# A change to a kernel

A Trainium2 kernel in Tile. Each change is traced through the code before it is run; then its result is given, and at the end why.

## The inputs

The reference program's inputs, by name, type and shape:

~~~text
x: float32 [8, 64, 64, 96]
L0_conv_in_proj_w: float32 [384, 96]
L0_conv_conv_w: float32 [192, 1, 3, 3]
L0_conv_conv_b: float32 [192]
L0_conv_x_proj_w: float32 [4, 38, 192]
L0_conv_dt_projs_w: float32 [4, 192, 6]
L0_conv_dt_projs_b: float32 [4, 192]
L0_conv_A_logs: float32 [768, 16]
L0_conv_Ds: float32 [768]
L0_conv_norm_g: float32 [192]
L0_conv_norm_b: float32 [192]
L0_conv_out_proj_w: float32 [96, 192]
L1_conv_in_proj_w: float32 [96, 384]
L1_conv_conv_w: float32 [192, 1, 3, 3]
L1_conv_conv_b: float32 [192]
L1_conv_x_proj_w: float32 [192, 38]
L1_conv_dt_proj_w: float32 [6, 192]
L1_conv_dt_proj_b: float32 [192]
L1_conv_A_log: float32 [192, 16]
L1_conv_D_skip: float32 [192]
L1_conv_out_proj_w: float32 [192, 96]
L1_conv_ln_g: float32 [192]
L1_conv_ln_b: float32 [192]
~~~

## The kernel

This version passes the check below. Parts that the changes do not touch are left out, as marked.

~~~python
import math
from contextlib import ExitStack, contextmanager
import concourse.bass as bass
import concourse.tile as tile
from concourse import mybir
from concourse._compat import with_exitstack
F32 = mybir.dt.float32
AF = mybir.ActivationFunctionType
ALU = mybir.AluOpType
PSUM = bass.MemoryType.PSUM
LATE = "in0", "in1", "cw0", "cw1", "cb0", "cb1", "spread", "pick"
NB, HH, WW, C = 8, 64, 64, 96
L = HH * WW
NH = 2
D = NH * C
N, R, K = 16, 6, 4
T = 1024
NT = L // T
MM = 512
SUB = T // MM
P = 128
Q = 4
GC = 32
GS = P // GC
# ... lines 25 to 31 stand in the diff
SETS = 4
AHEAD_BC = 4
PER = NG * NS
HEAD = 160
HN = K * HEAD
HEADS = HEAD, 40, 24, 16
OFFSETS = [2 * sum(HEADS[:i]) for i in range(len(HEADS))]
BLOCK = 2 * sum(HEADS)
HT = 2 * BLOCK
# ... lines 41 to 44 left out
def two_ss2d_layers(ctx: ExitStack, tc: tile.TileContext, t: dict, out: bass.AP):
    nc = tc.nc
    const = ctx.enter_context(tc.tile_pool(name="const", bufs=1))
    keep = ctx.enter_context(tc.tile_pool(name="keep", bufs=1))
    dram = ctx.enter_context(tc.tile_pool(name="dram", bufs=1, space=bass.MemoryType.DRAM))
    small = ctx.enter_context(tc.tile_pool(name="small", bufs=2))
    psum = psum_y = None
    @contextmanager
    def rotating(sums=2):
        nonlocal psum, psum_y
        with (
            tc.tile_pool(name="psum", bufs=2, space=PSUM) as psum,
            tc.tile_pool(name="psum_y", bufs=sums, space=PSUM) as psum_y,
# ... lines 58 to 93 left out
    for l in range(2):
        taps.append(const.tile([C + 1, NH, 9, C], F32, name=f"taps{l}"))
        nc.gpsimd.memset(taps[l][C:], 0.0)
        with tc.tile_pool(name="setup", bufs=1) as pool:
# ... lines 98 to 131 left out
            nc.tensor.matmul(got[name][:C, 0:1], w["group"], src, start=True, stop=True)
# ... lines 133 to 137 left out
        def tiny(out, src, func=AF.Identity, **more):
# ... lines 139 to 161 left out
        stages, got = group_norm_stages(st, bank)
        nc.scalar.preload_act_table_set("natural_log_exp_and_others")
        for stage in stages:
# ... lines 165 to 168 left out
    def padded(pool, name, first=True, rows=HH + 2):
# ... lines 170 to 193 left out
        def by_pe(r):
            ps = bank("ps_cv")
            for tap in range(9):
                nc.tensor.matmul(
                    ps[:C, :],
                    w[f"tap{l}"][:, tap, :],
                    tap_of(xn, r, step, tap),
                    start=tap == 0,
                    stop=tap == 8,
                )
            bias = w[f"cb{l}"][:, 0:1]
            at = slice(r * WW, (r + step) * WW)
            nc.scalar.activation(xc[:, 0, at], ps[:C, :], AF.Silu, bias=bias)
# ... lines 207 to 259 left out
        rows = T // WW
# ... lines 261 to 276 left out
        rows = T // WW
        at = xn[:, 1 + i * rows : 1 + (i + 1) * rows, 1 : 1 + WW]
        src = grid(x1T[:, i * T : (i + 1) * T])
        nc.vector.tensor_scalar(at, src, norm[0], norm[1], ALU.subtract, ALU.mult)
    def conv_second(x1T, st, xc, staged=None):
        with (
            tc.tile_pool(name="conv", bufs=1) as pool,
            tc.tile_pool(name="pmm", bufs=4, space=PSUM) as pmm,
            tc.tile_pool(name="ptap", bufs=1, space=PSUM) as ptap,
        ):
            bank = lambda name: pmm.tile([P, MM], F32, tag="mm", name=name)
# ... lines 288 to 303 left out
    def local(ap, by_column, start, n):
        if not by_column:
            return ap[:, start : start + n]
        cols = ap.rearrange("p (a b) -> p b a", b=T // HH)
        return cols[:, start // HH : (start + n) // HH, :]
# ... lines 309 to 311 left out
        far, far_col = xc_far[b]
        nc.sync.dma_start(far[:, h, at], v)
        rows = slice(at.start // WW, at.stop // WW)
# ... lines 315 to 320 left out
        t0 = unit["t0"]
        unit["u"] = upool.tile([C, NH, T], F32, name="u")
        src = xc_far[b][unit["column"]]
        nc.sync.dma_start(unit["u"], src[:, :, t0 : t0 + T])
    def skip_term(unit, h, y):
        t0 = unit["t0"]
        nc.scalar.mul(y[:, h, t0 : t0 + T], unit["u"][:, h, :], w["dsum0"][:, h : h + 1])
    def like(ap, by_column):
        return ap.rearrange("p (a b) -> p a b", b=HH) if by_column else ap
    def scan_parts(b):
        units, jobs, sets = [], [], []
        for k in range(K):
            order = range(NT) if k < 2 else range(NT - 1, -1, -1)
            for nth, i in enumerate(order):
# ... lines 335 to 337 left out
                for h in range(NH):
                    jobs.append(dict(unit=unit, h=h))
                    for g in range(NG):
                        group = dict(unit=unit, job=jobs[-1], h=h, g=g)
                        sets += [
                            dict(unit=unit, group=group, i=i, first=h == g == i == 0)
                            for i in range(NS)
                        ]
        if b >= 1:
            unit, more_jobs, more = short_parts(b - 1)
            units, jobs, sets = units + [unit], jobs + more_jobs, sets + more
        x_dbl = [dram.tile([2 * ROWS, L], F32, name=f"x_dbl{c}", bufs=2) for c in "rc"]
        return units, jobs, sets, x_dbl
    def short_parts(b):
        unit = dict(short=True, nth=None, n=HT, b=b)
        jobs, sets = [], []
        for h in range(NH):
            jobs.append(dict(unit=unit, h=h))
            for g in range(NG):
                group = dict(unit=unit, job=jobs[-1], h=h, g=g)
                sets.append(dict(unit=unit, group=group, i=0, first=False))
        return unit, jobs, sets
    def scan_rows(b, y, parts, plan, rows, beside):
# ... lines 361 to 366 stand in the diff
            tc.tile_pool(name="pacc", bufs=1, space=PSUM) as pacc,
            tc.tile_pool(name="pmisc", bufs=1, space=PSUM) as pmisc,
        ):
            units, jobs, sets, x_dbl = parts
            total = len(sets)
# ... lines 372 to 378 stand in the diff
                for n in range(-AHEAD, max(total + 4, max(plan, default=0) + 1)):
                    at = lambda i: sets[n + i] if 0 <= n + i < total else None
                    m, j = divmod(n + 1, PER)
                    if j == 0 and 0 <= m < len(jobs):
                        stages = []
                        if m + 2 < len(jobs):
                            prepare = short_ready if jobs[m + 2]["unit"]["short"] else ready_by_time
                            stages += prepare(x_dbl, jobs[m + 2], arena, pmisc)
                            unit = jobs[m + 2]["unit"]
                            if not unit["short"] and unit["k"] == 0:
                                h = jobs[m + 2]["h"]
                                stages.append((14, lambda u=unit, h=h: skip_term(u, h, y)))
                        if m // NH + 2 < len(units):
                            unit = units[m // NH + 2]
                            if m % NH == 0 and not unit["short"]:
                                stages.append((6, lambda u=unit: load_u(b, u)))
# ... lines 395 to 413 stand in the diff
                    read_out(at(-1), work)
                    early(at(2), work)
                    late = (n + 1) % NS == 0
                    if not late:
                        collect(at(-3), y, pacc)
                    for stage in plan.pop(n, []):
                        stage()
                    if late:
# ... lines 422 to 425 left out
    def place(i, k):
        start = k // 2 * BLOCK + OFFSETS[i] + k % 2 * HEADS[i]
        return slice(start, start + HEADS[i])
    def head_of(i, k):
        return slice(0, HEADS[i]) if k < 2 else slice(HEAD - HEADS[i], HEAD)
    def extend(ap):
        pairs = ap.rearrange("p (d a) -> p d a", d=2)
        for i in range(1, NS):
            for d in range(2):
                src = pairs[:, d, : 2 * HEAD].rearrange("p (k a) -> p k a", a=HEAD)
                dst = blocks(ap, i)[:, d, :].rearrange("p (k a) -> p k a", a=HEADS[i])
                nc.scalar.copy(dst, src[:, :, head_of(i, 2 * d)])
    def load_channels(rep, src):
        for s in range(GS):
            nc.sync.dma_start(rep[GC * s : GC * (s + 1)], src)
    def load_states(rep, src):
        for s in range(GS):
# ... lines 443 to 457 stand in the diff
    def replicate(s, x_dbl, loads):
        if s and s["group"]["h"] == 0 and s["group"]["g"] == 0 and not s["unit"]["short"]:
# ... lines 460 to 466 stand in the diff
    def replicate_short(s, c, loads):
        if s and s["unit"]["short"] and s["group"]["h"] == 0 and s["group"]["g"] == 0:
            unit = s["unit"]
            rep = loads.tile([P, T], F32, tag="bc_rep", name=f"{c}_rep", bufs=ring(s))
            unit[c, 0] = rep[:, :HT]
            at = R if c == "b" else R + N
# ... lines 473 to 478 stand in the diff
        src = x_dbl[k % 2][k // 2 * ROWS :, t0 : t0 + T]
        nc.sync.dma_start(unit["x_dbl"][: R + 1, :], src[: R + 1, :])
    def projection(x_dbl, unit, piece, pmisc):
        k, t0, col = unit["k"], unit["t0"], unit["column"]
        kept = x_dbl[k % 2]
        def product(s):
            at = slice(s * MM, (s + 1) * MM)
            unit["ps"] = pmisc.tile([P, MM], F32, tag="mm", name="ps_proj0")
            for hh in range(NH):
                nc.tensor.matmul(
                    unit["ps"][: 2 * ROWS, :],
                    w["wx0"][:, k % 2, hh, :],
                    local(unit["u"][:, hh, :], col, s * MM, MM),
# ... lines 492 to 494 left out
        def take(s):
            if s == 0:
                unit["x_dbl"] = piece.tile([2 * ROWS, T], F32, name="x_dbl0")
            nc.scalar.activation(
                unit["x_dbl"][:, s * MM : (s + 1) * MM],
                unit["ps"][: 2 * ROWS, :],
                AF.Identity,
                bias=w["one_rows"],
            )
            if s == SUB - 1:
                nc.sync.dma_start(kept[:, t0 : t0 + T], unit["x_dbl"])
        if k >= 2:
            return [(6, lambda: low_rows(x_dbl, unit, piece))]
        return [
            (2, lambda: product(0)),
            (3, lambda: take(0)),
            (3, lambda: product(1)),
            (4, lambda: take(1)),
# ... lines 513 to 528 stand in the diff
        halves = [slice(s * MM, (s + 1) * MM) for s in range(SUB)]
        def argument(s):
            job["ps"] = pmisc.tile([P, MM], F32, tag="mm", name="ps_dt0")
            nc.tensor.matmul(
                job["ps"][:C, :],
                w["dtw0"][:, k, h * C : (h + 1) * C],
                unit["x_dbl"][: R + 1, halves[s]],
                start=True,
                stop=True,
            )
        def parts(s):
            if s == 0:
                job["dt"] = piece.tile([C, T], F32, name="dt0")
                job["z"] = piece.tile([C, T], F32, name="z0")
            nc.scalar.activation(job["dt"][:, halves[s]], job["ps"][:C, :], AF.Relu)
            nc.scalar.activation(job["z"][:, halves[s]], job["ps"][:C, :], AF.Abs)
        def exponential():
            nc.scalar.activation(job["z"], job["z"], AF.Exp, scale=-1.0)
        def logarithm():
            job["ln"] = piece.tile([C, T], F32, name="ln0")
            nc.scalar.activation(job["ln"], job["z"], AF.Ln, bias=1.0)
        def rounded():
            job["dtu"] = piece.tile([C, T], F32, name="dtu0")
            nc.scalar.activation(job["dtu"], job["z"], AF.Identity, bias=1.0)
        def rounding():
            nc.scalar.activation(job["dtu"], job["dtu"], AF.Identity, bias=1.0, scale=-1.0)
        def sums():
            z, ln = job["z"], job["ln"]
            nc.vector.tensor_tensor(z, z, job["dtu"], ALU.add)
            nc.vector.tensor_tensor(ln, ln, z, ALU.add)
            nc.vector.tensor_tensor(ln, ln, job["dt"], ALU.add)
            job["dt"] = ln
        return [
            (0, lambda: argument(0)),
            (1, lambda: parts(0)),
            (1, lambda: argument(1)),
            (2, lambda: parts(1)),
            (3, exponential),
            (4, rounded),
            (5, rounding),
            (6, logarithm),
            (10, sums),
            (13, lambda: take_product(job)),
            (15, lambda: store_deltas(job)),
        ]
    def ready_by_time(x_dbl, job, arena, pmisc):
        unit, h = job["unit"], job["h"]
# ... lines 576 to 581 left out
        def argument(s):
            ps = pmisc.tile([P, MM], F32, tag="mm", name="ps_dt0")
            job["ps"] = ps[:, : BLOCKS * C].rearrange("p (j c) -> p j c", c=C)
            for j in range(BLOCKS):
                at = (s * BLOCKS + j) * P
                nc.tensor.matmul(
                    job["ps"][:, j, :],
                    unit["x_dbl"][: R + 1, at : at + P],
                    w["dtw0"][:, k, h * C : (h + 1) * C],
                    start=True,
                    stop=True,
                )
        def parts(s):
            if s == 0:
                job["z"], job["relu"] = term(0), term(1)
            nc.scalar.activation(of(s, "relu"), job["ps"], AF.Relu)
            nc.scalar.activation(of(s, "z"), job["ps"], AF.Abs)
        def exponential():
            nc.scalar.activation(job["z"], job["z"], AF.Exp, scale=-1.0)
        def rounded():
            job["e"] = term(2)
            nc.scalar.activation(job["e"], job["z"], AF.Identity, bias=1.0)
        def rounding():
            nc.scalar.activation(job["e"], job["e"], AF.Identity, bias=1.0, scale=-1.0)
        def logarithm():
# ... lines 607 to 610 left out
        def total(s):
            job["ps"] = pmisc.tile([P, MM], F32, tag="mm", name="ps_sp0")
            for j in range(BLOCKS):
                for i, name in enumerate(("z", "e", "ln", "relu")):
                    nc.tensor.matmul(
                        job["ps"][:C, j * P : (j + 1) * P],
                        job[name][:, s * BLOCKS + j, :],
                        w["whole_eye"],
                        is_transpose=True,
                        start=i == 0,
                        stop=i == 3,
# ... lines 622 to 647 stand in the diff
        def product(s):
            unit["ps"] = pmisc.tile([P, MM], F32, tag="mm", name="ps_short")
            at = halves[s]
            for hh in range(NH):
                nc.tensor.matmul(
                    unit["ps"][: R + 2 * N, : at.stop - at.start],
# ... lines 654 to 658 left out
        def take(s):
            if s == 0:
                unit["x_dbl"] = piece.tile([2 * ROWS, T], F32, name="x_dbl0")
            at, m = halves[s], R + 2 * N
            nc.scalar.copy(unit["x_dbl"][:m, at], unit["ps"][:m, : at.stop - at.start])
            if s == 1:
                unit["far"] = dram.tile([m, HT], F32, name="x_dbl1_short", bufs=2)
                nc.sync.dma_start(unit["far"], unit["x_dbl"][:m, :HT])
# ... lines 667 to 672 left out
    def short_ready(x_dbl, job, arena, pmisc):
        unit, h = job["unit"], job["h"]
        halves = [slice(d * BLOCK, (d + 1) * BLOCK) for d in range(2)]
        def bank(s, name):
            job["ps"] = pmisc.tile([P, MM], F32, tag="mm", name=name)
# ... lines 678 to 681 left out
        def argument(s):
            job["v"] = bank(s, "ps_dt1")
            lhs = w["dtw1"][:, 0, h * C : (h + 1) * C]
            nc.tensor.matmul(job["v"], lhs, unit["x_dbl"][:R, halves[s]], start=True, stop=True)
        def parts(s):
            if s == 0:
                job["dt"], job["z"] = tile_of("dt0"), tile_of("z0")
            bias = w["dtb1"][:, 0, h : h + 1]
            nc.scalar.activation(job["dt"][:, halves[s]], job["v"], AF.Relu, bias=bias)
            nc.scalar.activation(job["z"][:, halves[s]], job["v"], AF.Abs, bias=bias)
# ... lines 692 to 694 left out
            job["dtu"] = tile_of("dtu0")
# ... lines 696 to 703 left out
        def total(s):
            job["v"] = bank(s, "ps_sp1")
            for i, term in enumerate(("z", "dtu", "ln", "dt")):
                nc.tensor.matmul(
                    job["v"],
                    w["eye"],
                    job[term][:, halves[s]],
                    start=i == 0,
                    stop=i == 3,
                )
        def delta(s):
            nc.scalar.copy(job["ln"][:, halves[s]], job["v"])
        def product():
            nc.gpsimd.tensor_tensor(job["dtu"], job["ln"], xs[unit["b"]][:, h, :], ALU.mult)
# ... lines 718 to 723 left out
                job["cum"] = tile_of("dt0")
# ... lines 725 to 728 left out
        def lowest():
            extend(job["cum"])
            last = small.tile([C, NS * K], F32, name="last_short")
            for i in range(NS):
                for d in range(2):
# ... lines 734 to 737 left out
                    nc.scalar.activation(
# ... lines 739 to 741 left out
                        scale=w["least1"][:, h, i : i + 1],
# ... lines 743 to 746 left out
        def store():
# ... lines 748 to 752 left out
            for c in ("dt", "dtu", "cum"):
                job[f"{c}_far"] = dram.tile([C, HT], F32, name=f"{c}_short", bufs=3)
                nc.sync.dma_start(job[f"{c}_far"], job[c])
        return [
            (1, lambda: argument(0)),
            (2, lambda: parts(0)),
            (2, lambda: argument(1)),
            (3, lambda: parts(1)),
            (3, exponential),
            (4, logarithm),
            (4, rounded),
            (5, rounding),
            (6, lambda: total(0)),
            (7, lambda: delta(0)),
            (7, lambda: total(1)),
            (8, lambda: delta(1)),
            (8, lambda: running(1)),
            (8, lambda: again(0)),
            (9, product),
            (9, lambda: running(0)),
            (10, lowest),
            (11, store),
# ... lines 775 to 784 stand in the diff
            for i in range(NS):
                rate = w["a1"][:, column(s) + i :][:, :1]
                src = blocks(s["group"]["dt"], i)
                nc.scalar.activation(blocks(s["decay"], i), src, AF.Exp, scale=rate)
            return
        rate = s["unit"]["k"] * (D // GC * NS) + column(s)
        rate = w["a0"][:, rate : rate + 1]
        nc.scalar.activation(s["decay"], s["group"]["dt"], AF.Exp, scale=rate)
    def gate(s):
        if s and s["unit"]["short"]:
            for i in range(NS):
                rate = w["a1_half"][:, column(s) + i :][:, :1]
                cum = blocks(s["group"]["cum"], i)
                nc.scalar.activation(cum, cum, AF.Tanh, bias=half_log, scale=rate)
    def drive(s, short, pdrive):
        if s and s["i"] == 0 and s["unit"]["short"] == short:
            s["group"]["drive"] = pdrive.tile([P, T], F32, name="drive")[:, : s["unit"]["n"]]
            nc.scalar.copy(s["group"]["drive"], s["group"]["dtu"])
    def early(s, work):
        if s and by_gpsimd(s):
            s["buf"] = work.tile([P, T], F32, name="set", bufs=SETS)[:, : s["unit"]["n"]]
            b = s["unit"]["b", s["i"]]
            nc.gpsimd.tensor_tensor(s["buf"], s["group"]["dtu"], b, ALU.mult)
# ... lines 808 to 818 stand in the diff
                buf, s["group"]["cum"], 1.0, buf, ALU.add, ALU.mult
            )
            for d in (slice(0, BLOCK), slice(HT - 1, BLOCK - 1, -1)):
                nc.vector.tensor_tensor_scan(
                    buf[:, d], s["decay"][:, d], buf[:, d], 0.0, ALU.mult, ALU.add
                )
            return
        s["last"] = state[:, column(s) : column(s) + 1]
# ... lines 827 to 833 stand in the diff
        )
    def keep_state(s):
        if s and not s["unit"]["short"] and s["unit"]["nth"] < NT - 1:
            nc.scalar.copy(s["last"], s["buf"][:, edge(s["unit"])])
    def read_out(s, work):
        if s:
            s["out"] = work.tile([P, T], F32, name="out", bufs=4)[:, : s["unit"]["n"]]
            nc.gpsimd.tensor_tensor(s["out"], s["buf"], s["unit"]["c", s["i"]], ALU.mult)
    def collect(s, y, pacc):
        if not s:
            return
        unit, group = s["unit"], s["group"]
        h, g = group["h"], group["g"]
        if s["i"] == 0:
            group["acc"] = pacc.tile([P, MM], F32, name="acc0")
        if unit["short"]:
            for k in range(K):
                for i in range(NS):
                    nc.tensor.matmul(
                        group["acc"][GC * k : GC * (k + 1), head_of(i, k)],
# ... lines 854 to 857 left out
                        skip_group_check=True,
# ... lines 859 to 861 left out
        parts = [(group["acc"][GC * a : GC * (a + 1), :n], a * n) for a in range(Q)]
# ... lines 863 to 872 left out
        for acc, at in parts:
# ... lines 874 to 884 left out
        unit, h, g = s["unit"], s["group"]["h"], s["group"]["g"]
# ... lines 886 to 902 left out
    def conv_beside(plan, pmisc, pool, edged, l, src, far, norm, starts, ends=None):
        rows = MM // WW
# ... lines 905 to 922 left out
                job["ps"] = pmisc.tile([P, MM], F32, tag="mm", name="ps_conv")
# ... lines 924 to 939 left out
        def store(job, c, h):
# ... lines 941 to 951 left out
            full, part = divmod(HEAD, HH)
            at = slice(c * rows, (c + 1) * rows)
            dst = segment(1)[:, : full * HH].rearrange("p (a b) -> p a b", b=HH)
            nc.scalar.copy(dst[:, :, at], by_col[:, :full, :])
            dst = segment(3)[:, part:].rearrange("p (a b) -> p a b", b=HH)
# ... lines 957 to 962 left out
        for c in range(L // MM):
            put(max(starts[2 * c][0] - 8, -1), load, c)
            put(max(starts[2 * c][0] - 4, 1), normalize, c)
            for h in range(NH):
                job = {}
                step, counts, wait = starts[2 * c + h]
                first = 0
                for n in counts:
                    put(step, products, job, c, h, first, n)
                    first += n
                    step += 1
                assert first == 9
                put(step, curve, job)
                put(step + wait, product, job)
                put(step + wait + 1, store, job, c, h)
        if ends is not None:
            for h in range(NH):
                put(step + wait + 2 + h, extend, ends[:, h, :])
    def windows(first, n, b):
        found = []
# ... lines 983 to 997 stand in the diff
            plan = {}
            edged = pool.tile([C + 1, MM // WW + 2, WW + 2], F32, name="edged")
            nc.gpsimd.memset(edged[:C], 0.0)
            nc.gpsimd.memset(edged[C:], 1.0)
            if b >= 1:
                xc1_far[b - 1] = dram.tile([C, NH, L], F32, name="xc1_far", bufs=2)
                xs[b - 1] = pool.tile([C, NH, HT], F32, name="x_short")
                conv_beside(
                    plan, pmisc, pool, edged, 1, x1[b - 1], xc1_far[b - 1], norm1[b - 1],
                    windows(0, 16, b), xs[b - 1],
                )
            if b + 1 < NB:
                far_maps(b + 1)
                conv_beside(
                    plan, pmisc, pool, edged, 0, t["x"][b + 1], b + 1, norm0[b + 1],
# ... lines 1013 to 1016 left out
    def states_rep(x_dbl, n, piece):
        far = dram.tile(list(x_dbl.shape), F32, name="x_dbl1_far")
        nc.sync.dma_start(far, x_dbl)
        reps = []
        for c, at in (("b", R), ("c", R + N)):
            reps.append(piece.tile([P, NS, n], F32, name=f"{c}_rep1"))
# ... lines 1023 to 1025 left out
    def segments(ap):
        by_col = ap.rearrange("p (a b) -> p b a", b=WW)
        full, part = divmod(HEAD, HH)
# ... lines 1029 to 1036 left out
    def scan_last(b, xc):
        unit, jobs, sets = short_parts(b)
        unit["ring"] = 4
        with (
            tc.tile_pool(name="piece", bufs=1) as piece,
            tc.tile_pool(name="loads", bufs=2) as loads,
            tc.tile_pool(name="work", bufs=2) as work,
        ):
            xs[b] = piece.tile([C, NH, HT], F32, name="x_short")
            for h in range(NH):
                for k, at, src in segments(xc[:, h, :]):
                    dst = xs[b][:, h, place(0, k)][:, at]
                    nc.vector.tensor_copy(shaped(dst, src), src)
                extend(xs[b][:, h, :])
            with tc.tile_pool(name="pmisc", bufs=4, space=PSUM) as pmisc:
                for _, stage in short_projection(None, unit, piece, pmisc):
                    stage()
                arena = piece.tile([P, 4 * T], F32, name="arena")
                for job in jobs:
                    for _, stage in short_ready(None, job, arena, pmisc):
                        stage()
                for h in range(NH):
                    for i in range(NT):
                        at = xc[:, h, i * T : (i + 1) * T]
                        nc.vector.tensor_scalar(
                            at, at, w["dsum1"][:, h : h + 1], None, ALU.mult
                        )
            with (
                tc.tile_pool(name="pslot", bufs=2, space=PSUM) as pslot,
                tc.tile_pool(name="pdrive", bufs=1, space=PSUM) as pdrive,
                tc.tile_pool(name="pacc", bufs=2, space=PSUM) as pacc,
                tc.manual_schedule(),
            ):
# ... lines 1070 to 1079 stand in the diff
                    collect(at(-2), xc, pacc)
                    add_sums(at(-3), xc)
    def add_sums(s, y):
        if not s:
            return
        h, g = s["group"]["h"], s["group"]["g"]
        for k, at, dst in segments(y[GC * g : GC * (g + 1), h, :]):
            part = shaped(s["group"]["acc"][GC * k : GC * (k + 1), at], dst)
            nc.vector.scalar_tensor_tensor(dst, part, 0.5, dst, ALU.mult, ALU.add)
    def scan_phase(l, xc, y):
        with tc.tile_pool(name="piece", bufs=1) as piece, tc.tile_pool(
            name="work", bufs=NS
        ) as work:
            load_late(piece, "spread")
            jobs = []
            for k in range(K):
                order = range(NT) if k < 2 else range(NT - 1, -1, -1)
                for nth, i in enumerate(order):
                    for h in range(NH):
                        jobs.append(dict(k=k, nth=nth, t0=i * T, h=h))
# ... lines 1100 to 1107 left out
    def prepare(l, xc, jobs, n, states, piece):
        job = jobs[n]
        k, nth, t0, h = job["k"], job["nth"], job["t0"], job["h"]
        first, last = nth == 0, nth == NT - 1
# ... lines 1112 to 1116 left out
                states["cum"] = piece.tile([C, NH], F32, name="cstate")
# ... lines 1118 to 1120 left out
            ps = psum.tile([P, T], F32, tag="ps", name="ps_proj")
# ... lines 1122 to 1130 left out
            x_dbl = piece.tile([m, T], F32, name="x_dbl", bufs=1)
# ... lines 1132 to 1136 left out
        ps = psum.tile([P, T], F32, tag="ps", name="ps_dt")
# ... lines 1138 to 1147 left out
        dtu = piece.tile([C, T], F32, name="dtu")
# ... lines 1149 to 1153 left out
        nc.scalar.activation(z, z, AF.Exp, scale=-1.0)
# ... lines 1155 to 1157 left out
        nc.scalar.activation(z, ln, AF.Exp, scale=-1.0)
# ... lines 1159 to 1169 left out
            cum = piece.tile([C, T], F32, name="cum")
# ... lines 1171 to 1182 left out
    def ordered(ap, job):
        return ap[:, ::-1] if job["backward"] else ap
# ... lines 1185 to 1187 left out
        rep = psum.tile([P, T], F32, tag="ps", name="ps_rep")
# ... lines 1189 to 1198 left out
        col = (job["h"] * NG + g) * NS
        rates = [w[f"a{l}"][:, job["kw"] * (D // GC * NS) + col + i :][:, :1] for i in range(NS)]
        decay, hidden = ([work.tile([P, T], F32, name=x) for _ in range(NS)] for x in "dh")
        rep = spread(job["dt"], g)
        for i in range(NS):
            nc.scalar.activation(decay[i], rep, AF.Exp, scale=rates[i])
        rep = spread(job["cum"], g)
        for i in range(NS):
            nc.scalar.activation(hidden[i], rep, AF.Sigmoid, bias=log_eps, scale=rates[i])
        rep = spread(job["dtu"], g)
# ... lines 1209 to 1234 left out
    def out_phase(*streams, plan=None, brief=None):
        with (
            tc.tile_pool(name="final", bufs=1) as pool,
            tc.tile_pool(name="pmm", bufs=2, space=PSUM) as pmm,
            tc.tile_pool(name="pvar", bufs=2, space=PSUM) as pvar,
            tc.tile_pool(name="pz", bufs=2, space=PSUM) as pz,
            tc.tile_pool(name="prow", bufs=1, space=PSUM) as prow,
# ... lines 1242 to 1266 left out
                ps = pmm.tile([P, MM], F32, tag="mm", name="ps_zb")
# ... lines 1268 to 1382 left out
    def finish_second(norm, y, chunk, dst):
        def done(i, ps, x):
            nc.vector.tensor_tensor(x, ps, x, ALU.add)
            return lambda: nc.scalar.dma_start(dst[:, i * MM : (i + 1) * MM], x)
# ... lines 1387 to 1395 left out
    def first_norm(b, bank):
        st = stats_tile()
        with tc.tile_pool(name="stats", bufs=2) as pool:
            for i in range(L // MM):
                piece = pool.tile([C, MM], F32, name="x_st")
                nc.sync.dma_start(piece, t["x"][b][:, i * MM : (i + 1) * MM])
                chunk_stats(st, i, piece)
        return group_norm(st, bank)
    def first_deltas(b, load, pool, bank):
# ... lines 1405 to 1412 stand in the diff
        with tc.tile_pool(name="pfirst", bufs=2, space=PSUM) as pfirst:
            bank = lambda name: pfirst.tile([P, MM], F32, tag="mm", name=name)
            with tc.tile_pool(name="map0", bufs=1, side="right") as pool0:
                xc = pool0.tile([C, NH, L], F32, name="xc0")
                with tc.tile_pool(name="first", bufs=1) as pool:
                    norm0[0] = conv_first(t["x"][0], xc, pool, bank)
                def load(unit):
                    unit["u"] = upool.tile([C, NH, T], F32, name="u")
                    t0 = unit["t0"]
                    nc.sync.dma_start(unit["u"], xc[:, :, t0 : t0 + T])
                with tc.tile_pool(name="before", bufs=1) as pool:
                    parts, stages = first_deltas(0, load, pool, pfirst)
                    for stage in stages:
                        stage()
                    far_maps(0)
                    for h in range(NH):
                        for i in range(NT):
                            at = slice(i * T, (i + 1) * T)
# ... lines 1431 to 1440 left out
    def short_sum(b, pool, brief, put):
        y1 = pool.tile([C, NH, L], F32, tag="map", name="y1")
        ys = brief.tile([C, NH, HN], F32, name="ys")
        rows = T // WW
        full, part = divmod(HEAD, HH)
# ... lines 1446 to 1472 left out
        def load_sums(h, g):
            dst = ys[GC * g : GC * (g + 1), h, :].rearrange("c (k a) -> c k a", a=HEAD)
# ... lines 1475 to 1488 left out
    def planner():
        plan = {}
        def put(step, stage, *args):
            plan.setdefault(step, []).append(lambda: stage(*args))
        return plan, put
    def between(b, y):
        st = stats_tile()
        with (
            tc.tile_pool(name="before", bufs=1, side="right") as before,
            tc.tile_pool(name="xs", bufs=1) as xpool,
            tc.tile_pool(name="behind", bufs=1) as pool,
        ):
            plan, put = planner()
            streams = [finish_first(b, y, st, xpool)]
            if b >= 1:
                streams.append(second_of(b - 1, pool, before, xpool, put))
            found = {}
            def beside(pmm):
# ... lines 1507 to 1514 stand in the diff
                put(24, nc.scalar.preload_act_table_set, "natural_log_exp_and_others")
                for step, stage in zip((17, 18, 19, 20, 21, 24), stages, strict=True):
                    put(step, stage)
                if b + 2 < NB:
                    ahead = stats_tile()
                    pieces = []
                    def piece(i):
                        pieces.append(before.tile([C, MM], F32, name="x_st", bufs=3))
# ... lines 1523 to 1526 left out
                    stages, found[0] = group_norm_stages(ahead, bank)
                    for step, stage in zip((13, 14, 15, 16, 17, 18), stages, strict=True):
                        put(step, stage)
                return plan
            out_phase(*streams, plan=beside, brief=before)
            for kind, norm, image in ((1, norm1, b), (0, norm0, b + 2)):
                if kind in found:
                    norm[image] = tuple(found[kind][x] for x in ("gm", "r", "shift"))
        return found["parts"]
    def finish(b, y):
        st = stats_tile()
        found = {}
        with tc.tile_pool(name="x1T", bufs=1, side="right") as pool1:
            x1T = pool1.tile([C, L], F32, name="x1T")
            with (
                tc.tile_pool(name="maps", bufs=1) as maps,
                tc.tile_pool(name="last", bufs=1, side="right") as last,
            ):
                late_conv(1, last)
                xn = padded(last, "xn1")
                with tc.tile_pool(name="behind", bufs=1) as pool:
# ... lines 1548 to 1558 left out
                        bank = lambda name: pmm.tile([P, MM], F32, tag="mm", name=name)
# ... lines 1560 to 1572 left out
    def general_second(b):
        with tc.tile_pool(name="x1T", bufs=1) as pool1:
# ... lines 1575 to 1583 left out
            for h in range(NH):
                nc.vector.tensor_scalar(
                    y[:, h, :], xc[:, h, :], w["dsum1"][:, h : h + 1], None, ALU.mult
# ... lines 1587 to 1590 left out
    w["least1"] = const.tile([C, NH, NS], F32, name="least1")
    with tc.tile_pool(name="setup", bufs=1) as pool:
        rates = pool.tile([C, NH, N], F32, name="rates")
        nc.sync.dma_start(rates, t["a1_rows"])
        nc.scalar.activation(rates, rates, AF.Exp)
        by_set = rates.rearrange("p h (i s) -> p h i s", s=GS)
        nc.vector.tensor_reduce(w["least1"], by_set, mybir.AxisListType.X, ALU.min)
    worst = const.tile([C, 1], F32, name="worst")
# ... lines 1599 to 1604 stand in the diff
            for b in range(NB):
                y = keep.tile([C, NH, L], F32, name="map")
                with (
                    tc.tile_pool(name="rows", bufs=1) as rows,
                    tc.tile_pool(name="beside", bufs=1) as pool,
                ):
                    scan_rows(b, y, parts, beside(b, pool), rows, pool)
                if b + 1 < NB:
                    parts = between(b, y)
    finish(NB - 1, y)
    with rotating():
        ps = psum.tile([P, T], F32, tag="ps", name="ps_flag")
        nc.tensor.matmul(ps[:1, :C], worst, w["eye"], start=True, stop=True)
# ... lines 1618 to 1694 left out
~~~

## The check

Each version is built for the chip and then run in the instruction-level simulator with its race detector on. The run must end, and the outputs must be finite and agree with the reference within bounds. A version can fail by a data race, a semaphore race, a deadlock, NaN or inf, wrong values, a read of memory that it has not written, or a refusal by the build. The simulator fills memory that was never written with NaN and refuses most reads of bytes that still belong to an earlier tile. Tile gives a tile its slot at its first write; tiles of one tag take their slots in the order in which the code first writes them, while other ready work may be reordered; a deadlock over slots is found when the kernel is built.

## Change 1, to the kernel above

~~~diff
--- before.py
+++ after.py
@@ -25,7 +25,12 @@
 NG = C // GC
 NS = N // GS
 BLOCKS = MM // P
-HALF = 2 * (T // P) * C
+HALF = T // 2
+RB = P // 2
+NR = HALF // RB
+PARTS = 4
+BY_PE = 1
+RING = 2 * NS
 ROWS = R + 1 + 2 * N
 PE_ROWS = 40
 AHEAD = 5
@@ -361,6 +366,7 @@
         with (
             tc.tile_pool(name="loads", bufs=2, side="right") as loads,
             tc.tile_pool(name="piece", bufs=1) as piece,
+            tc.tile_pool(name="diagonals", bufs=1) as diagonals,
             tc.tile_pool(name="work", bufs=2) as work,
             tc.tile_pool(name="pslot", bufs=2, space=PSUM) as pslot,
             tc.tile_pool(name="pdrive", bufs=1, space=PSUM) as pdrive,
@@ -372,7 +378,7 @@
             plan = plan(pmisc)
             with tc.manual_schedule():
                 state = None
-                arena = piece.tile([P, 4 * T], F32, name="arena")
+                arena = piece.tile([P, 5 * T], F32, name="arena")
                 plan.setdefault(-1, []).insert(0, lambda: low_rows(x_dbl, units[1], rows))
                 for h in range(NH):
                     plan.setdefault(h, []).append(lambda h=h: skip_term(units[0], h, y))
@@ -395,19 +401,29 @@
                             if m % NH == 1:
                                 project = short_projection if unit["short"] else projection
                                 stages += project(x_dbl, unit, rows, pmisc)
+                        if m + 1 < len(jobs) and m > 0 and not jobs[m + 1]["unit"]["short"]:
+                            first = 8 + m % NH if m + 2 < K * NT * NH or len(jobs) == K * NT * NH else 4
+                            steps = (first, first + 1, first + 1, first + 2)
+                            stages += zip(steps, turning(jobs[m + 1], pmisc))
                         for step, stage in stages:
                             plan.setdefault(n + step, []).append(stage)
-                    fetch(at(AHEAD), False, loads)
-                    fetch(at(2), True, loads)
+                    fetch(at(AHEAD), ("dt",), False, loads)
+                    fetch(at(AHEAD - 1), ("dtu",), False, loads)
+                    fetch(at(2), ("dt", "dtu", "cum"), True, loads)
                     replicate(at(AHEAD_BC), x_dbl, loads)
+                    spread_diagonal(at(2 * PER), x_dbl)
+                    head = sets[0] if n == -AHEAD else at(2 * NS - 1)
+                    load_diagonal(head, range(1), diagonals)
+                    load_diagonal(at(NS - 1), range(1, PARTS), diagonals)
                     replicate_short(at(AHEAD_BC), "b", loads)
                     replicate_short(at(AHEAD_BC - 1), "c", loads)
                     if at(0) and at(0)["unit"]["nth"] == 0 and at(0)["first"]:
                         state = piece.tile([P, D // GC * NS], F32, name="state0", bufs=2)
                     advance_set(at(0), state, work)
                     keep_state(at(-1))
-                    fill(at(1), pslot)
-                    drive(at(2), False, pdrive)
+                    product_by_pe(at(1), pslot)
+                    fill(at(1), pslot, work)
+                    drive(at(1), False, pdrive)
                     drive(at(1), True, pdrive)
                     release(at(-4), y, beside)
                     gate(at(1))
@@ -443,15 +459,15 @@
             part = src[s : s + 1].broadcast_to([GC, *src.shape[1:]])
             nc.sync.dma_start(rep[GC * s : GC * (s + 1)], part)
     def ring(s):
-        return s["unit"].get("ring", 2 * NS + 1)
-    def fetch(s, short, loads):
+        return s["unit"].get("ring", RING)
+    def fetch(s, names, short, loads):
         if s and s["i"] == 0 and s["unit"]["short"] == short:
             group, n = s["group"], s["unit"]["n"]
-            for c in ("dt", "dtu", "cum") if short else ("dt", "dtu"):
-                if c == "cum":
-                    rep = loads.tile([P, T], F32, tag="bc_rep", name="cum_rep", bufs=ring(s))
+            for c in names:
+                if short and c != "dt":
+                    rep = loads.tile([P, T], F32, tag="bc_rep", name=f"{c}_rep", bufs=ring(s))
                 else:
-                    rep = loads.tile([P, T], F32, name=f"{c}_rep")
+                    rep = loads.tile([P, T], F32, name=f"{c}_rep", bufs=2 if c == "dt" else 1)
                 group[c] = rep[:, :n]
                 src = group["job"][f"{c}_far"][GC * group["g"] :, :][:GC, :]
                 load_channels(group[c], src)
@@ -460,7 +476,9 @@
             unit = s["unit"]
             rows = x_dbl[unit["k"] % 2][unit["k"] // 2 * ROWS :, unit["t0"] : unit["t0"] + T]
             for c, at in (("b", R + 1), ("c", R + 1 + N)):
-                rep = loads.tile([P, T], F32, tag="bc_rep", name=f"{c}_rep", bufs=2 * NS + 1)
+                if c == "b" and by_pe(s):
+                    continue
+                rep = loads.tile([P, T], F32, tag="bc_rep", name=f"{c}_rep", bufs=RING)
                 src = rows[at + GS * s["i"] :, :][:GS, :]
                 load_states(rep, src)
                 unit[c, s["i"]] = rep
@@ -473,6 +491,66 @@
             for i in range(NS):
                 src = blocks(unit["far"][at + GS * i :, :][:GS, :], i)
                 load_states(blocks(unit[c, 0], i), src)
+    def spread_diagonal(s, x_dbl):
+        if not s or s["unit"]["short"] or not s["first"]:
+            return
+        unit = s["unit"]
+        far = unit["diagonal"] = diagonal_far[(unit["k"] * NT + unit["nth"]) % 2]
+        whole = far[:]
+        dst = bass.AP(
+            tensor=whole.tensor,
+            offset=whole.offset,
+            ap=[[NR * GS * RB + 1, RB], [GS * RB, NR], [RB, GS], [P // 2 * NR * GS * RB, 2]],
+        )
+        row = unit["k"] // 2 * ROWS + R + 1 + GS * BY_PE
+        src = x_dbl[unit["k"] % 2][row : row + GS, unit["t0"] : unit["t0"] + T]
+        nc.sync.dma_start(dst, src.rearrange("s (h b r) -> r b s h", h=2, b=NR))
+    def load_diagonal(s, parts, diagonals):
+        if not s or s["unit"]["short"] or not s["first"]:
+            return
+        n = NR // PARTS
+        for i in parts:
+            part = diagonals.tile([P, n, GS, RB], F32, name="diagonal", bufs=PARTS + 1)
+            nc.sync.dma_start(part, s["unit"]["diagonal"][:, i * n : (i + 1) * n])
+            s["unit"]["diagonal", i] = part
+    def product_by_pe(s, pslot):
+        if not s or not by_pe(s):
+            return
+        group, n = s["group"], NR // PARTS
+        s["drive"] = pslot.tile([P, T], F32, name="decay")
+        turned, at = group["job"]["turned"], slice(GC * group["g"], GC * (group["g"] + 1))
+        for b in range(NR):
+            for i in range(GS):
+                for h in range(2):
+                    rows = slice(RB * h, RB * (h + 1))
+                    start = HALF * h + RB * b
+                    nc.tensor.matmul(
+                        s["drive"][GC * i : GC * (i + 1), start : start + RB],
+                        turned[rows, b, at],
+                        s["unit"]["diagonal", b // n][rows, b % n, i, :],
+                        start=True,
+                        stop=True,
+                        skip_group_check=True,
+                    )
+    def turning(job, pmisc):
+        def turn(s):
+            if s == 0:
+                job["turned"] = upool.tile([P, NR, C], F32, name="turned")
+            ps = pmisc.tile([P, MM], F32, tag="mm", name="ps_turn")
+            job["v"] = ps[:, : NR // 2 * C].rearrange("p (b c) -> p b c", c=C)
+            src = job["dtu"].rearrange("c (b q) -> c b q", b=NR)
+            for b in range(NR // 2):
+                nc.tensor.matmul(
+                    job["v"][:, b, :],
+                    src[:, s * (NR // 2) + b, :],
+                    w["eye"],
+                    is_transpose=True,
+                    start=True,
+                    stop=True,
+                )
+        def take(s):
+            nc.scalar.copy(job["turned"][:, s * (NR // 2) : (s + 1) * (NR // 2), :], job["v"])
+        return [lambda: turn(0), lambda: take(0), lambda: turn(1), lambda: take(1)]
     def low_rows(x_dbl, unit, piece):
         k, t0 = unit["k"], unit["t0"]
         unit["x_dbl"] = piece.tile([2 * ROWS, T], F32, name="x_dbl0")
@@ -513,16 +591,23 @@
         ]
     def take_product(job):
         col = job["unit"]["column"]
-        nc.gpsimd.tensor_tensor(
-            like(job["dtu"], col),
-            like(job["dt"], col),
-            local(job["unit"]["u"][:, job["h"], :], col, 0, T),
-            ALU.mult,
-        )
+        u = local(job["unit"]["u"][:, job["h"], :], col, 0, T)
+        if col:
+            u = u.rearrange("c (h b) r -> c h b r", h=2)
+        else:
+            u = in_turn(u)
+        nc.gpsimd.tensor_tensor(turned_view(job["dtu"]), in_turn(job["dt"]), u, ALU.mult)
+    def in_turn(ap):
+        return ap.rearrange("c (h b r) -> c h b r", h=2, b=NR)
+    def turned_view(ap):
+        return ap.rearrange("c (b h r) -> c h b r", h=2, b=NR)
     def store_deltas(job):
         for c in ("dt", "dtu"):
-            job[f"{c}_far"] = dram.tile([C, T], F32, name=f"{c}_far", bufs=3)
-            nc.sync.dma_start(job[f"{c}_far"], job[c])
+            far = job[f"{c}_far"] = dram.tile([C, T], F32, name=f"{c}_far", bufs=3)
+            if c == "dt":
+                nc.sync.dma_start(far, job[c])
+            else:
+                nc.sync.dma_start(in_turn(far), turned_view(job[c]))
     def ready_first(x_dbl, job, piece, pmisc):
         unit, h = job["unit"], job["h"]
         k, t0, col = unit["k"], unit["t0"], unit["column"]
@@ -622,26 +707,27 @@
                     )
         def delta(s):
             if s == 0:
-                job["dt"] = arena[:C, 3 * T :]
+                job["dt"] = arena[:C, 3 * T : 4 * T]
             nc.scalar.copy(job["dt"][:, s * MM : (s + 1) * MM], job["ps"][:C, :])
         def product():
-            job["dtu"] = arena[:C, HALF : HALF + T]
+            job["dtu"] = arena[:C, 4 * T :]
             take_product(job)
+        late = 1 - h
         return [
-            (0, lambda: argument(0)),
-            (1, lambda: parts(0)),
-            (1, lambda: argument(1)),
-            (2, lambda: parts(1)),
-            (3, exponential),
-            (5, rounded),
-            (6, rounding),
-            (7 if h == 0 else 6, logarithm),
-            (10, lambda: total(0)),
-            (11, lambda: delta(0)),
-            (11, lambda: total(1)),
-            (12, lambda: delta(1)),
-            (13, product),
-            (14, lambda: store_deltas(job)),
+            (late, lambda: argument(0)),
+            (1 + late, lambda: parts(0)),
+            (1 + late, lambda: argument(1)),
+            (2 + late, lambda: parts(1)),
+            (3 + late, exponential),
+            (4 + late, rounded),
+            (5 + late, rounding),
+            (6 + late, logarithm),
+            (11 - late, lambda: total(0)),
+            (12 - late, lambda: delta(0)),
+            (12 - late, lambda: total(1)),
+            (13 - late, lambda: delta(1)),
+            (14 - late, product),
+            (15 - late, lambda: store_deltas(job)),
         ]
     def short_projection(x_dbl, unit, piece, pmisc):
         halves = [slice(d * BLOCK, (d + 1) * BLOCK) for d in range(2)]
@@ -775,10 +861,18 @@
         ]
     def column(s):
         return (s["group"]["h"] * NG + s["group"]["g"]) * NS + s["i"]
+    def by_pe(s):
+        return s["i"] == BY_PE and not s["unit"]["short"]
     def by_gpsimd(s):
-        return s["i"] == NS - 1
-    def fill(s, pslot):
+        return s["i"] == 0 and s["group"]["g"] != 1 and not s["unit"]["short"]
+    def fill(s, pslot, work):
         if not s:
+            return
+        if by_pe(s):
+            s["decay"] = work.tile([P, T], F32, name="decay_far", bufs=1)
+            rate = s["unit"]["k"] * (D // GC * NS) + column(s)
+            rate = w["a0"][:, rate : rate + 1]
+            nc.scalar.activation(s["decay"], s["group"]["dt"], AF.Exp, scale=rate)
             return
         s["decay"] = pslot.tile([P, T], F32, name="decay")[:, : s["unit"]["n"]]
         if s["unit"]["short"]:
@@ -808,11 +902,15 @@
     def advance_set(s, state, work):
         if not s:
             return
-        unit = s["unit"]
+        unit, source = s["unit"], s.get("buf")
         if not by_gpsimd(s):
             s["buf"] = work.tile([P, T], F32, name="set", bufs=SETS)[:, : unit["n"]]
-            b = unit["b", s["i"]]
-            nc.vector.tensor_tensor(s["buf"], s["group"]["drive"], b, ALU.mult)
+            if by_pe(s):
+                source = s["drive"]
+            else:
+                b = unit["b", s["i"]]
+                nc.vector.tensor_tensor(s["buf"], s["group"]["drive"], b, ALU.mult)
+                source = s["buf"]
         if unit["short"]:
             buf = s["buf"]
             nc.vector.scalar_tensor_tensor(
@@ -827,7 +925,7 @@
         nc.vector.tensor_tensor_scan(
             ordered(s["buf"], unit),
             ordered(s["decay"], unit),
-            ordered(s["buf"], unit),
+            ordered(source, unit),
             0.0 if unit["nth"] == 0 else s["last"],
             ALU.mult,
             ALU.add,
@@ -983,15 +1081,11 @@
         last = K * NT * NH - (0 if b >= 1 else NH)
         for m in range(first, first + n):
             at = m * PER - 1
-            unit = m // NH + 2
-            projects = m % NH == 1 and (unit < K // 2 * NT or b >= 1 and unit == K * NT)
             assert m < last
             if b >= 1 and m + NH >= K * NT * NH:
                 found.append((at + 10, (3, 3, 3), 1))
-            elif projects:
-                found.append((at + 5, (3, 3, 3), 1))
             else:
-                found.append((at + 3, (3, 2, 2, 2), 2))
+                found.append((at + 3 + m % NH, (3, 3, 3), 1))
         return found
     def beside(b, pool):
         def make(pmisc):
@@ -1070,10 +1164,10 @@
                 for n in range(-4, len(sets) + 4):
                     at = lambda i: sets[n + i] if 0 <= n + i < len(sets) else None
                     replicate_short(at(AHEAD_BC), "b", loads)
-                    fetch(at(2), True, loads)
+                    fetch(at(2), ("dt", "dtu", "cum"), True, loads)
                     replicate_short(at(AHEAD_BC - 1), "c", loads)
                     advance_set(at(0), None, work)
-                    fill(at(1), pslot)
+                    fill(at(1), pslot, None)
                     drive(at(1), True, pdrive)
                     gate(at(1))
                     read_out(at(-1), work)
@@ -1405,8 +1499,10 @@
         units, jobs, sets, x_dbl = parts = scan_parts(b)
         stages = [(0, lambda i=i: load(units[i])) for i in range(2)]
         stages += projection(x_dbl, units[0], pool, bank)
+        stages.append((0, lambda: spread_diagonal(sets[0], x_dbl)))
         for job in jobs[:NH]:
             stages += ready_first(x_dbl, job, pool, bank)
+            stages += [(0, stage) for stage in turning(job, bank)]
         stages += projection(x_dbl, units[1], pool, bank)
         return parts, [stage for _, stage in stages]
     def begin():
@@ -1507,8 +1603,10 @@
                 bank = lambda name: pmm.tile([P, MM], F32, tag="mm", name=name)
                 load = lambda unit: load_u(b + 1, unit)
                 found["parts"], stages = first_deltas(b + 1, load, before, pmm)
-                steps = (0, 0) + (1, 2, 2, 3) + (4, 5, 5, 6, 6, 7, 7, 6, 8, 9, 9)
-                steps += (8, 9, 9, 10, 10, 11, 12, 14, 15, 16, 16) + (11, 12, 12, 13)
+                steps = (0, 0) + (1, 2, 2, 3) + (4,) + (4, 5, 5, 6, 6, 7, 7, 6, 8, 9, 9)
+                steps += (11, 12, 12, 13)
+                steps += (8, 9, 9, 10, 10, 11, 12, 14, 15, 16, 16) + (18, 19, 19, 20)
+                steps += (11, 12, 12, 13)
                 for step, stage in zip(steps, stages, strict=True):
                     put(step, stage)
                 stages, found[1] = group_norm_stages(st, bank)
@@ -1599,6 +1697,12 @@
     nc.vector.memset(worst, 2.0 * GONE)
     x1 = dram.tile([NB, C, L], F32, name="x1")
     xc_far, xc1_far, ys_far, xs, norm0, norm1 = ({} for _ in range(6))
+    diagonal_far = [dram.tile([P, NR, GS, RB], F32, name=f"diagonal{i}") for i in range(2)]
+    with tc.tile_pool(name="setup", bufs=1) as pool:
+        zero = pool.tile([P, NR, GS, RB], F32, name="zero")
+        nc.gpsimd.memset(zero, 0.0)
+        for far in diagonal_far:
+            nc.sync.dma_start(far, zero)
     with tc.tile_pool(name="u", bufs=2) as upool:
         parts = begin()
         with tc.manual_schedule():
~~~

### Trace

1. Hunks in diff order.
   - Constants: `HALF`=512, `RB`=64, `NR`=8, `PARTS`=4, `RING`=8. A `diagonals` SBUF pool is added and the arena grows to 5T.
   - Main loop: `fetch` is split (dt at 5, dtu at 4), `spread_diagonal`, two `load_diagonal` calls, `product_by_pe` and `turning` are added, and `drive` moves to at(1).
   - Ring: bc_rep falls from 9 to 8 slots, short dtu joins that tag, and long dtu_rep has one slot.
   - `replicate` skips b for i=1. dtu is stored in turned order. `ready_by_time` steps move.
   - `fill`/`advance_set`: i=1 uses SBUF decay and a PSUM product. `by_gpsimd` becomes i=0, g≠1.
   - Windows, `scan_last` calls, `first_deltas` stages and steps, and two zeroed DRAM tiles change.

2. Diagonal geometry. In `spread_diagonal`, element (r,b,s,h) goes to r·2049+b·256+s·64+h·131072, which is row 64h+r, column (b,s,r). The largest index is 129087+1792+192+131072=262143, the last of 128·2048 elements. The source `"s (h b r) -> r b s h"` gives time 512h+64b+r. Off-diagonal bytes come from `nc.sync.dma_start(far, zero)`. There are 4096 four-byte descriptors over 16 engines, far below 65,535 each. Whether the builder objects to the strided last dim is not printed.

3. Product layout. `turned_view` places time 512h+64b+r at b·128+64h+r, so the transpose of block b puts it in partition 64h+r. The matmul gives dtu·B at column `HALF * h + RB * b`, the same time. For a column unit, `local` is [C,16,64], and `(h b)` splits 16 into 2·8. `store_deltas` undoes the order for DRAM. Values agree.

4. Can the two row tiles collide? The Trainium skill's PSUM page says writes from different row tiles of one tiling mode into one bank × quadrant raise an error. Rows 0-63 write columns 0-511 and rows 64-127 write 512-1023, which are separate 2 KiB banks. Each product has start=True and nothing accumulates, so bit clearing is harmless.

5. Operands. For i=1 the scan reads SBUF `decay_far` and PSUM `s["drive"]`, hence one PSUM tensor. GpSimd's `early` reads dtu and b from SBUF. PSUM in the scan phase is pslot 4 banks, pdrive 2, pacc 1, pmisc 1, a total of 8, as the product borrows the "decay" name.

6. Diagonal timing, unit start S. The spread is at n=S-24. The projection of a unit u≥2 with k < 2 is planned at n=24u-37=S-37, and its store is near S-33. Unit 0 is spread in `first_deltas`; unit 1 at n=0 after its projection. Part 0 loads at S-7 (n=-5 for unit 0), parts 1..3 at S-3. The old unit's last product is set S-3, issued at n=S-4. Five slots hold four old parts plus one new. `diagonal_far[u % 2]` was last read at S-51. The next image's unit 0 takes index 0 while unit 15 used 1.

7. Groups. dtu_rep with one slot is written at S-4 and read by `early` at S-2 and `drive` at S-1; the next load is at n=S. pdrive is rewritten after `advance_set` for i=3 in the same step. dt_rep with two slots reloads at S+3, after the last fill at S+2.

8. bc_rep, long units. Seven tiles per unit. New b0,c0 at S-4 find b0 freed (early at S-6) plus the spare. c1 at S-3 waits for read_out of S-4 in that step. The same-step waits continue to c3. The SP queue waits on GpSimd or VectorE work whose inputs were issued on SP earlier, so no cycle forms.

9. bc_rep, short sets. There are 2+12 tiles over 8 slots. Would strict rotation evict `b`? The old `scan_last` ran 2+6 tiles in 4 slots, with b live throughout, so slots come from a free pool. The live peak is b, c, two dtu, three cum: 7. At the handover, cum0 waits for c1's read_out or for b2's last read in `advance_set`, both at n=S-2. In `scan_last` with 4 slots, dtu1 waits for drive(0), and cum1 for advance(0) at n=0. That advance needs only dt0, dtu0, cum0 and b, all queued earlier on SP, so it makes progress.

10. pmisc has one bank. Even m: arguments 1,2; parts 2,3; conv 3,4,5, curve 6; turn 8,9, take 9,10; total 10,11, delta 11,12. Odd m: arguments 0,1; projection 2,3, take 3,4; conv 4,5,6, curve 7; turn 9,10; total 11,12; delta 12,13. At even step 3 conv is written before `parts(1)` in program order, and at 10 total(0) before the last take. PE waits for an ACT read that needs no later PE work. No foreign allocation falls inside a nine-tap group. `short_projection`'s steps are left out; conv now starts at 4 there instead of 5.

11. Arena and turned. dtu at 4T is written at relative 13/14 and turned at 20..23; the next job writes at 25 or later. Before the short jobs, turning starts at relative 16, after product. `turned` has two slots, and job j-1's last product precedes the writes for j+1. The definition of `term` is left out.

12. `between`. Stage count is 2+4+1+11+4+11+4+4=41, and steps supply 2+4+1+11+4+11+4+4. Turning of job 0 and the projection of unit 1 both sit at 11,12,12,13, so both pmm banks can be held from 11 to 12. Could `ps_zb` then block PE while ACT needs it before take(0)? The out_phase loop that would decide it is left out, so this stays open and no cycle is shown.

13. Space. Arena +4096 B, diagonals +10240, turned +6144, decay_far +4096, less 4096 for bc_rep and 4096 for dtu_rep: +16384 B per partition. The full total cannot be formed from the printed lines.

14. Weighing. The riskiest new access is PE writing both halves of a pslot tile from two row tiles; `start = HALF * h + RB * b` closes it. Timing, values and ring use close. The open risks are the doubled pmm holding in `between` and the unseen SBUF total. A pass is the forecast, with deadlock as the main alternative.

Verdict before the run: it passes the check (chance of passing: 66 in 100).

### Result

The version deadlocked.

~~~text
DeadlockException: Deadlock detected!
Tile dtu0_17001 (needed by I-17002, InstActivation from kernel.py::637) is waiting for a slot of tag 'dtu0' (without tag= or offset=, a tile's tag is its name) of pool 'before' (bufs=1); all of that tag's slots are held by dtu0_16873.
Tile ps_turn_17029 (needed by I-17030, InstMatmult from kernel.py::543) is waiting for a slot of tag 'mm' of pool 'pmm' (bufs=2); all of that tag's slots are held by ps_proj0_17003, ps_turn_16996.
If the tiles on a line above must be live at the same time, raise bufs= for their tag or give some of them another tag.
  line 1794, in kernel: with tile.TileContext(nc) as tc:
~~~

## Trying a fix

Step 12 saw both `pmm` banks held, but not the `dtu0` cycle. In `between`, job 1's `rounded` is planned at 11 (I-17002, ScalarE, line 637); it needs the only `dtu0` slot of `before`, held by job 0's dtu0_16873. That tile is now read by `turn(1)`, planned at 12 (I-17030, line 543). Its ps_turn_17029 needs an `mm` slot, held by ps_turn_16996 and ps_proj0_17003, whose `take(0)`s run on ScalarE at 12, behind `rounded`. The first added `(11, 12, 12, 13)` set this off. A repair must issue both transposes and the freeing copy before `rounded`. Job 0's four stages at 11 precede it in put order; a second `dtu0` slot would cost 4096 bytes. Job 1's turning likewise need not hold a bank between steps.

~~~diff
--- before.py
+++ after.py
@@ -1605,6 +1605,6 @@
                 found["parts"], stages = first_deltas(b + 1, load, before, pmm)
                 steps = (0, 0) + (1, 2, 2, 3) + (4,) + (4, 5, 5, 6, 6, 7, 7, 6, 8, 9, 9)
-                steps += (11, 12, 12, 13)
-                steps += (8, 9, 9, 10, 10, 11, 12, 14, 15, 16, 16) + (18, 19, 19, 20)
+                steps += (11, 11, 11, 11)
+                steps += (8, 9, 9, 10, 10, 11, 12, 14, 15, 16, 16) + (18, 18, 18, 18)
                 steps += (11, 12, 12, 13)
                 for step, stage in zip(steps, stages, strict=True):
~~~

Step 11 now runs both turns and takes before `rounded` and the projection's `product(0)`, so `dtu0` and the turning's banks are released by earlier instructions. The step count stays 41. No turning bank outlives its step, so `ps_zb` meets no new holder. At 18 a group-norm bank, from left-out lines, could still leave too few slots. The scan's own slots may hide a second fault; a pass is more likely than not. Chance of passing: 66 in 100.

The patched version was refused by the build.

~~~text
ValueError: Unable to balance aps with more than 3 dims for APs diagonal0_173 and x_dblr_482 with shapes [64, 32, 2, 1, 1] and [64, 8, 4, 2, 1]; aps [[2049, 64], [64, 32], [131072, 2], [1, 1], [1, 1]] and [[1, 64], [64, 8], [4096, 4], [512, 2], [1, 1]]
  Generated at kernel.py:507
  line 1794, in kernel: with tile.TileContext(nc) as tc:
~~~

### A second try, on top of the first

The first fault is gone: no deadlock is reported. It hid this one, which step 2 left open as the strided last dim. At line 507 one DMA writes diagonal0_173 from x_dblr_482. The source has r, b, s, h as [1, 64], [64, 8], [4096, 4], [512, 2]; the destination merges b and s into [64, 32]. With unit dims both print five, and more than 3 cannot be balanced. The `ap=` and rearrange of `spread_diagonal` set it off. A repair has to leave at most three dims, the trailing unit included: one DMA for each state and half, with shape [64, 8]. `store_deltas` has likely the same slip: the turned side keeps c, h, b, r, while the DRAM side can merge h, b and r. One DMA per half leaves three there.

~~~diff
--- before.py
+++ after.py
@@ -498,12 +498,15 @@
         far = unit["diagonal"] = diagonal_far[(unit["k"] * NT + unit["nth"]) % 2]
         whole = far[:]
-        dst = bass.AP(
-            tensor=whole.tensor,
-            offset=whole.offset,
-            ap=[[NR * GS * RB + 1, RB], [GS * RB, NR], [RB, GS], [P // 2 * NR * GS * RB, 2]],
-        )
         row = unit["k"] // 2 * ROWS + R + 1 + GS * BY_PE
         src = x_dbl[unit["k"] % 2][row : row + GS, unit["t0"] : unit["t0"] + T]
-        nc.sync.dma_start(dst, src.rearrange("s (h b r) -> r b s h", h=2, b=NR))
+        src = src.rearrange("s (h b r) -> s h r b", h=2, b=NR)
+        for i in range(GS):
+            for h in range(2):
+                dst = bass.AP(
+                    tensor=whole.tensor,
+                    offset=whole.offset + h * (P // 2 * NR * GS * RB) + i * RB,
+                    ap=[[NR * GS * RB + 1, RB], [GS * RB, NR]],
+                )
+                nc.sync.dma_start(dst, src[i, h, :, :])
     def load_diagonal(s, parts, diagonals):
         if not s or s["unit"]["short"] or not s["first"]:
@@ -608,5 +611,7 @@
                 nc.sync.dma_start(far, job[c])
             else:
-                nc.sync.dma_start(in_turn(far), turned_view(job[c]))
+                for h in range(2):
+                    dst, src = in_turn(far)[:, h, :, :], turned_view(job[c])[:, h, :, :]
+                    nc.sync.dma_start(dst, src)
     def ready_first(x_dbl, job, piece, pmisc):
         unit, h = job["unit"], job["h"]
~~~

Each diagonal DMA now has shape [64, 8] on both sides, so three dims remain even with a trailing unit dim. The stored half has three dims, like the load of `u`. The bytes written are the same: eight DMAs of 512 elements still make 4096. More waits on the SP queue are the new risk; a value fault further on remains untested. A pass is slightly more likely than not. Chance of passing: 60 in 100.

The patched version passed the check.

The pass shows that the two patches together clear the deadlock and the refusal, in the simulator and not on a chip. They cure both; the turning planned in `between` gives up its spread over steps, and two copies become ten, while the turning in `scan_rows` keeps its steps. The 18s and the `store_deltas` hunk were not tested alone. "A repair must issue both transposes" is too strong: a second `dtu0` slot would also end the cycle. "the trailing unit included" is not in the message. Nor did step 2 leave this refusal open: it asked about the strided last dim, and the message names the number of dims.

## Why change 1 failed

Work queued on an in-order engine cannot free a slot that an earlier entry of that queue waits for, directly or through another engine. Slots of one tag are taken in program order, so a release that frees a slot for the waiting write has to be reachable without passing that write. Before the change, the last printed reader of job 0's `dtu` was its store at 9, ahead of the next write.

The second fault has its own rule: the two sides of a DMA have to be balanced within three dims, and the build refuses those it cannot balance.

On a chip. The build stops while the instructions are being ordered, so no program exists and nothing reaches a chip.

The trace in hindsight. Step 12 went wrong. It found that turning and projection "both sit at 11,12,12,13, so both pmm banks can be held", then looked only for `ps_zb` as the third party and left the point open.

It listed the stage counts but never set job 1's (8, 9, 9, 10, 10, 11, 12, ...) beside job 0's turning. The sixth entry is `rounded`, whose tile comes from a pool opened as `tc.tile_pool(name="before", bufs=1, side="right")`. These lines are printed. The loop of `out_phase` that runs the plan is left out, and the first try takes it to run the stages of a step in put order, as `scan_rows` does.

Step 11 asked this lifetime question of the arena's `dtu` and of `turned`, but not of `dtu0` in `ready_first`. Step 14 then closed timing and ring use as a whole.

Step 2 checked the diagonal's bytes and descriptor count, and left open only the strided last dim. It did not count the dims that stay unmerged on each side, which is what the build refused. The patched version splits that copy by state and half.

To carry over. When a change adds a late reader to a tile under hand-placed steps, compare its step with the first write of the tile that needs the slot next. If the reader comes later, check whether it needs, directly or through another engine, a slot in PSUM or SBUF which only work queued behind that write on the same engine would release. For a new rearranging DMA, also count the dims that each side keeps after merging.
